# A change to a kernel

A Trainium2 kernel in Tile. Each change is traced through the code before it is run; then its result is given, and at the end why.

## The inputs

From the reference program:

~~~python
kernel_name = 'mk_adj_resnorm_d4_adj_128_9e183b'
~~~

The reference program's inputs, by name, type and shape:

~~~text
x: float32 [2708, 128]
adj: float32 [2708, 2708]
L0_gnn_W1: float32 [128, 128]
L0_gnn_b1: float32 [128]
L0_gnn_W2: float32 [128, 128]
L0_gnn_b2: float32 [128]
L1_gnn_W: float32 [128, 128]
L1_gnn_a: float32 [1, 256]
L2_gnn_W: float32 [128, 128]
L2_gnn_b: float32 [128]
L3_gnn_W: float32 [128, 256]
L3_gnn_b: float32 [128]
~~~

## The kernel

This version passes the check below. Parts that the changes do not touch are left out, as marked.

~~~python
from contextlib import ExitStack
import concourse.bass as bass
import concourse.tile as tile
from concourse import mybir
from concourse.masks import make_identity
from concourse._compat import with_exitstack
F32 = mybir.dt.float32
U32 = mybir.dt.uint32
I32 = mybir.dt.int32
BF16 = mybir.dt.bfloat16
AF = mybir.ActivationFunctionType
ALU = mybir.AluOpType
AX = mybir.AxisListType
P = 128
CW = 512
RES = 6
TOPK = 4
BJ = 62
KC = 126
# ... lines 20 to 24 left out
DEG_EPS = 1e-6
class Due:
    def __init__(self):
        self.n, self.work = 0, []
    def at(self, n, f, *args):
        self.work.append((n, len(self.work), f, args))
        self.work.sort(key=lambda w: w[:2])
    def tick(self):
        self.n += 1
        while self.work and self.work[0][0] <= self.n:
            _, _, f, args = self.work.pop(0)
# ... lines 36 to 56 left out
):
    nc = tc.nc
    N, D = x.shape
    assert D == P
    T = (N + P - 1) // P
# ... lines 62 to 64 left out
    C = len(starts)
    assert N - starts[-1] <= CW
    FULL = N // P
    LAST = N - FULL * P
    S = T - RES
    NB = (N + BJ - 1) // BJ
    NCH = NB // CH
    NQ = NB // 2
    assert NB == NCH * CH == NQ * 2 and NCH >= 8 and 2 * NCH <= 32 and NB * 2 <= P
    HALF = N // 2
    pw = [min(P, N - t * P) for t in range(T)]
    cw = [b - a for a, b in zip(starts, [*starts[1:], N])]
    cols = [slice(a, a + w) for a, w in zip(starts, cw)]
    assert 0 < LAST <= 32
    GROUPS = 3
    def few(c):
        g = c % GROUPS * 32
        return slice(g, g + LAST)
    chunk_tiles = [range(a // P, (a + w + P - 1) // P) for a, w in zip(starts, cw)]
    const = ctx.enter_context(tc.tile_pool(name="const", bufs=1))
    big = ctx.enter_context(tc.tile_pool(name="big", bufs=1))
    stream = ctx.enter_context(tc.tile_pool(name="stream", bufs=3))
    small = ctx.enter_context(tc.tile_pool(name="small", bufs=3))
    psum = ExitStack()
    acc_pool = psum.enter_context(tc.tile_pool(name="acc", bufs=6, space=bass.MemoryType.PSUM))
    mis_pool = psum.enter_context(tc.tile_pool(name="mis", bufs=2, space=bass.MemoryType.PSUM))
    dram = ctx.enter_context(tc.tile_pool(name="dram", bufs=1, space=bass.MemoryType.DRAM))
    def acc_tile():
        return acc_pool.tile([P, CW], F32, tag="acc", name="acc")
    def mis_tile():
        return mis_pool.tile([P, CW], F32, tag="mis", name="mis")
    res = big.tile([P, RES, N], F32, tag="res", name="res")
    if LAST:
        nc.gpsimd.memset(res[:, RES - 1, :], 0.0)
    for _ in range(3):
        strip = stream.tile([P, N], F32, tag="strip", name="strip")
        nc.gpsimd.memset(strip, 0.0)
    xs = big.tile([P, T, D], F32, tag="xs", name="xs")
# ... lines 103 to 105 left out
        t0, t1 = ts[0], min(ts[-1] + 1, FULL)
# ... lines 107 to 109 left out
    ident = const.tile([P, P], F32, tag="ident", name="ident")
# ... lines 111 to 118 left out
        return load_const(bass.AP(tensor=src.tensor, offset=src.offset, ap=[[0, P], [1, cols]]), cols, name)
    hT = big.tile([P, N], F32, tag="hT", name="hT")
    mv = const.tile([P, T, 2], F32, tag="mv", name="mv")
    nc.vector.memset(mv, 1.0)
    def evacuate(n, dst, src):
        if n % 2:
            nc.scalar.copy(dst, src)
        else:
            nc.vector.tensor_copy(dst, src)
    def load_panel(g, c, pool=stream):
        s = pool.tile([P, 4, CW], F32, tag="strip", name="part")
# ... lines 130 to 134 left out
    def spread(rows, engine=None):
        for g in range(1, GROUPS):
            (engine or nc.scalar.copy)(rows[few(g)], rows[few(0)])
    def by_panels(weights, done, tick=None, ready=(), first=None, behind=None):
        ready = list(ready)
        accs = {}
        def product(c, i, src, w):
            lhsT = weights(i)[few(c) if i == FULL else slice(None)]
            start = c not in accs
            if start:
                accs[c] = acc_tile()
            stop = tick is None and i == (FULL if c % GROUPS == 0 else FULL - 1)
            nc.tensor.matmul(accs[c][: lhsT.shape[-1], :w], lhsT=lhsT, rhs=src, start=start, stop=stop)
        for c in range(C):
            w = cw[c]
            for i in [*(first if first and c == 0 else range(FULL)), *([FULL] if c % GROUPS == 0 else [])]:
                if i == FULL:
                    for n in range(c, c + GROUPS):
                        product(n, i, res[few(n), i - S, cols[n]], cw[n])
                    done(c, accs[c])
                    for _ in range(GROUPS if tick is not None else 0):
                        tick()
                    continue
                if i < S:
                    if i % 4 == 0:
                        if ready:
                            part = ready.pop(0)
                        elif behind is not None:
                            with tc.issue_after(behind):
                                part = load_panel(i // 4, c)
                            behind = None
                        else:
                            part = load_panel(i // 4, c)
                    src = part[:, i % 4, :w]
                else:
                    src = res[:, i - S, cols[c]]
                product(c, i, src, w)
                if i == FULL - 1 and c % GROUPS:
                    done(c, accs[c])
                if tick is not None:
                    tick()
    def into_hT(then):
        def done(c, acc):
            nc.scalar.copy(hT[:, cols[c]], acc[:, : cw[c]])
            then(c, chunk_tiles[c])
        return done
    def rows_of(y):
        return lambda i: y[:, i, :]
    def inv_sqrt(dst, src):
        nc.scalar.activation(dst, src, AF.Sqrt)
        nc.vector.reciprocal(dst, dst)
    def scale_rows(dst, src, s, ts):
        t0, t1 = ts[0], ts[-1] + 1
# ... lines 188 to 192 left out
    def normalize(ts, xs):
        t0, t1 = ts[0], ts[-1] + 1
        for t in ts:
            st = small.tile([P, 6], F32, tag="st", name="st")
            nc.vector.bn_stats(st[: pw[t]], xs[: pw[t], t, :])
            nc.vector.bn_aggr(mv[: pw[t], t, :], st[: pw[t]])
        rstd = small.tile([P, 4], F32, tag="rstd", name="rstd")
        nc.vector.tensor_scalar_add(rstd[:, : t1 - t0], mv[:, t0:t1, 1], LN_EPS)
        inv_sqrt(rstd[:, : t1 - t0], rstd[:, : t1 - t0])
        for t in ts:
            nc.vector.tensor_scalar(
                xs[: pw[t], t, :], xs[: pw[t], t, :], mv[: pw[t], t, 0:1], rstd[: pw[t], t - t0 : t - t0 + 1],
                op0=ALU.subtract, op1=ALU.mult,
            )
    def linear(t, wgt):
        po = mis_tile()
        nc.tensor.matmul(po[: pw[t], :D], lhsT=hT[:, t * P : t * P + pw[t]], rhs=wgt, start=True, stop=True)
        return po
    deg = const.tile([P, T], F32, tag="deg", name="deg")
    nc.vector.memset(deg, 1.0)
    dinv = const.tile([P, T], F32, tag="dinv", name="dinv")
    y = big.tile([P, T, D], F32, tag="y", name="y")
    d2inv = const.tile([P, T], F32, tag="d2inv", name="d2inv")
    att1 = ctx.enter_context(tc.tile_pool(name="att1", bufs=1))
    rr = att1.tile([P, T], F32, tag="rr", name="rr")
# ... lines 218 to 220 left out
    f_out = att1.tile([P, T], F32, tag="f_out", name="f_out")
    csort = att1.tile([P, NQ], F32, tag="csort", name="csort")
# ... lines 223 to 230 left out
    def atile(shape, name, dt=F32):
        return att1.tile([P] + shape, dt, tag=name, name=name)
    iota_i = atile([P], "iota_i", I32)
    nc.gpsimd.iota(iota_i, pattern=[[1, P]], base=0, channel_multiplier=0)
    iota = atile([P], "iota")
    nc.vector.tensor_copy(iota, iota_i)
    node_i = atile([T], "node_i", I32)
    nc.gpsimd.iota(node_i, pattern=[[P, T]], base=0, channel_multiplier=1)
# ... lines 239 to 263 left out
    after = atile([T], "after")
# ... lines 265 to 274 left out
    with tc.tile_pool(name="knn", bufs=1) as knn:
# ... lines 276 to 284 left out
        def make_z(ts):
            po = mis_tile()
# ... lines 287 to 301 left out
        def turn_z(c, ts):
            pt = mis_tile()
# ... lines 304 to 306 left out
        def split_norms(c, ts):
            t0, w = ts[0], len(ts)
            parts = small.tile([P, 4, 3], F32, tag="parts", name="parts")
# ... lines 310 to 325 left out
        def add(c, i, src, first=False, last=False):
# ... lines 327 to 330 left out
        def add_group(c, g, part, last=False):
# ... lines 332 to 342 left out
        def finish(c):
# ... lines 344 to 347 left out
            def norms():
                parts = split_norms(c, ts)
                due.at(due.n + 4, turn_norms, c, ts, parts)
            due.at(due.n + 7, norms)
        G = S // 4
        with (
            tc.tile_pool(name="load", bufs=4) as load,
            tc.tile_pool(name="degp", bufs=2) as degp,
            tc.manual_schedule(engines={nc.tensor.engine}),
        ):
            wait = None
            for c in range(C):
                w = cw[c]
                load_x(chunk_tiles[c])
                parts = [load_panel(g, c, load if g < G - 1 else stream) for g in range(G)]
# ... lines 363 to 388 left out
                full = sum(pw[t] == P for t in ts)
# ... lines 390 to 397 left out
                wait = (c, c, parts[c] if c < G else None, c == C - 1)
                if c == C - 2:
# ... lines 400 to 402 left out
                    wl_sb = load_const(w_lap_t, D, "w_lap")
                    wx_sb = load_const(w_cat_t[:D, :], D, "w_cat_x")
                    wh_sb = load_const(w_cat_t[D:, :], D, "w_cat_h")
                    b1_sb = load_rows(b1, D, "b1")
                    b2_sb = load_rows(b2, D, "b2")
                    bl_sb = load_rows(b_lap, D, "b_lap")
                    bc_sb = load_rows(b_cat, D, "b_cat")
# ... lines 410 to 438 left out
        def weigh(ts):
# ... lines 440 to 458 left out
            full = min(t1, FULL)
# ... lines 460 to 468 left out
        with tc.tile_pool(name="keys", bufs=3) as keys:
            for n, t in enumerate([*range(4, S), *range(4), *range(S, T)]):
                p = pw[t]
                z2 = small.tile([P, P], F32, tag="z", name="z2")
                nc.scalar.mul(z2[:, :p], zT[:, t * P : t * P + p], 2.0)
                key = keys.tile([P, N], F32, tag="key", name="key")
                pks = [acc_tile() for _ in range(C)]
                def norms(c):
                    cs = cols[c]
                    nc.tensor.matmul(pks[c][:p, : cw[c]], lhsT=ones3[:, :p], rhs=nsq3[:, cs], start=True, stop=False)
                if n:
                    for c in range(C):
                        norms(c)
                for c in range(C) if n else (5, 3, 2, 4, 1, 0):
                    if not n:
                        norms(c)
                    cs = cols[c]
                    nc.tensor.matmul(pks[c][:p, : cw[c]], lhsT=z2[:, :p], rhs=zT[:, cs], start=False, stop=True)
                    nc.scalar.copy(key[:p, cs], pks[c][:p, : cw[c]])
                nc.vector.max(near[:p, t, :], key[:p])
                nc.vector.max_index(where[:p, t, :], near[:p, t, :], key[:p])
                if t == T - 6:
                    weigh(range(0, T - 5))
                if t == T - 3:
                    weigh(range(T - 5, T - 2))
# ... lines 494 to 500 stand in the diff
    late = ExitStack()
    got_pool = late.enter_context(tc.tile_pool(name="got", bufs=16, side="right"))
    near_sum_pool = late.enter_context(tc.tile_pool(name="near_sum", bufs=1, side="right"))
    sum_pool = late.enter_context(tc.tile_pool(name="sum", bufs=1, side="right"))
    near_sum = near_sum_pool.tile([P, T, D], F32, tag="near_sum", name="near_sum")
    def sum_near(t):
        p = pw[t]
        g = near_sum[:p, t, :]
        for k in range(TOPK):
            got = got_pool.tile([P, D], F32, tag="got", name="got")
            nc.gpsimd.indirect_dma_start(
                out=got[:p, :], out_offset=None, in_=y2_rows[:, :],
                in_offset=bass.IndirectOffsetOnAxis(ap=where[:p, t, k : k + 1], axis=0),
                bounds_check=N - 1, oob_is_err=False,
# ... lines 515 to 517 left out
            else:
                nc.vector.scalar_tensor_tensor(
                    g, got[:p], sim[:p, t, k : k + 1], g, op0=ALU.mult, op1=ALU.add
                )
    def add_near(c, acc):
        ts = chunk_tiles[c]
# ... lines 524 to 538 left out
    def norm0(ts):
        po = mis_tile()
# ... lines 541 to 552 left out
    def turn(c):
        pt = mis_tile()
# ... lines 555 to 557 left out
        xTs[c] = sum_pool.tile([P, CW], F32, tag="xT", name="xT", bufs=3)
        nc.scalar.copy(xTs[c][:, : cw[c]], pt[:, : cw[c]])
    def find_c(c):
# ... lines 561 to 563 left out
        for t in chunk_tiles[c]:
            p, o = pw[t], t * P - starts[c]
            own = small.tile([P, P], F32, tag="junk", name="own")
# ... lines 567 to 570 left out
    def times_w(c, t):
        p, o = pw[t], t * P - starts[c]
        po = mis_tile()
# ... lines 574 to 595 left out
            junk = sum_pool.tile([P, N], BF16, tag="copy", name="junk")
# ... lines 597 to 605 left out
    at = due.at
# ... lines 607 to 609 left out
    def end_pass2(c, acc):
        n = max(due.n + 1, near_at[chunk_tiles[c][-1]] + 3)
        ts = chunk_tiles[c]
# ... lines 613 to 632 left out
        else:
# ... lines 634 to 648 left out
            for k, t in enumerate(ts):
                at(n + 11 + k, compare, t)
                at(n + 11 + k, times_w, c, t)
                at(n + 11 + k, rank_rows, t)
                at(n + 14 + k, rank_columns, t)
    with tc.manual_schedule(engines={nc.tensor.engine, nc.vector.engine, nc.scalar.engine}):
        by_panels(
            rows_of(y2), end_pass2, due.tick, ready, [*range(S - 4), *range(S, T - 2), *range(S - 4, S), T - 2], written
# ... lines 657 to 659 left out
    sums = ExitStack()
    more_pool = sums.enter_context(tc.tile_pool(name="more", bufs=2, side="right"))
    ready = [load_panel(g, 0, more_pool if (g + 1) % 5 > 2 else stream) for g in range(S // 4)]
    ready.append(load_panel(0, 1))
    lwx = ctx.enter_context(tc.tile_pool(name="lwx", bufs=1))
    val_q = lwx.tile([P, T, 3, NQ], F32, tag="xws", name="val_q")
    val_b = lwx.tile([P, T, 3, NB], F32, tag="lw", name="val_b")
    lc_pool = sums.enter_context(tc.tile_pool(name="lc", bufs=1))
    lc = lc_pool.tile([P, T, 32], F32, tag="lc", name="lc")
    with tc.tile_pool(name="rank", bufs=1) as rank:
        def rtile(shape, name, dt=F32):
            return rank.tile([P] + shape, dt, tag=name, name=name)
        order = ExitStack()
        order.enter_context(tc.manual_schedule(engines={nc.tensor.engine, nc.vector.engine, nc.scalar.engine}))
# ... lines 674 to 681 stand in the diff
                    nc.tensor.transpose(ps[:, k - o : k - o + P], col[:, k // P : k // P + 1].to_broadcast([P, P]), ident)
                nc.scalar.activation(row[:, o:e], ps[:, : e - o], AF.Exp, scale=0.99)
        nc.gpsimd.dma_start(
            xw_rows[: FULL * P, :].rearrange("(t p) d -> p t d", p=P), xwe[:, :FULL, :D]
        )
        nc.gpsimd.dma_start(xw_rows[FULL * P :, :], xwe[:LAST, FULL, :D])
        nc.vector.memset(lc[:, :, 2 * NCH :], 0.0)
        neg_r = rtile([T], "neg_r")
        nc.vector.tensor_scalar_mul(neg_r, rr, -1.0)
# ... lines 691 to 695 left out
        lp = pw[T - 1]
        nc.vector.tensor_add(rk_f[:lp, T - 1 :], after[:lp, T - 1 :], rows_m[:lp, T - 1 :])
        def pick_c(ranks, name):
            n = ranks.shape[-1]
            first = big.tile([P, n, T], F32, tag="hT", name=name)
            grid = [P, n, T]
            nc.vector.tensor_tensor(
                first, rk_f[:, None, :].to_broadcast(grid), ranks[:, :, None].to_broadcast(grid), op=ALU.is_equal
# ... lines 704 to 721 left out
        b_j = rtile([T], "b_j")
# ... lines 723 to 725 left out
        whole(b_j, rk_f, BJ)
        turn_of(s_j, b_j, chain)
        whole(tile_j, s_j, 2)
        nc.vector.scalar_tensor_tensor(b_j, b_j, -float(BJ), rk_f, op0=ALU.mult, op1=ALU.add)
        nc.vector.scalar_tensor_tensor(b_j, s_j, float(BJ + 2), b_j, op0=ALU.mult, op1=ALU.add)
        nc.vector.scalar_tensor_tensor(b_j, tile_j, -float(P), b_j, op0=ALU.mult, op1=ALU.add)
        nc.vector.tensor_scalar_add(b_j, b_j, 2.0)
# ... lines 733 to 737 left out
        nc.vector.tensor_tensor(
            cut, c_cut[:, None, :].to_broadcast(grid), neg_r[:, :, None].to_broadcast(grid), op=ALU.is_ge
        )
        lc_v = lc[:, :, : 2 * NCH].rearrange("p t (a v) -> p t a v", v=2)
        nc.vector.tensor_mul(lc_v[:, :, :, 0], cut, e_r[:, :, None].to_broadcast(grid))
        nc.vector.scalar_tensor_tensor(
            lc_v[:, :, :, 1], cut, 0.5, f_r[:, :, None].to_broadcast(grid), op0=ALU.is_lt, op1=ALU.mult
        )
# ... lines 746 to 766 stand in the diff
        nc.vector.tensor_tensor(
            in_q, tile_j[:, :, None].to_broadcast(grid_q), iota[:, None, :NQ].to_broadcast(grid_q), op=ALU.is_equal
# ... lines 769 to 777 stand in the diff
            nc.gpsimd.memset(xws, 0.0)
            nc.scalar.activation(g_col, csort, AF.Exp, scale=0.99)
            nc.scalar.activation(g_inv, csort, AF.Exp, scale=-0.99)
            return xws
        blk = rtile([T], "blk")
        blk_b = rtile([T], "blk_b", BF16)
        in_b = rtile([T, NB], "in_b", BF16)
        half_t = (T + 1) // 2
        halves = [(0, half_t), (half_t, T)]
        def find_blocks():
            c_edge = to_all(c_part)
            for t0, t1 in halves:
                n = t1 - t0
                ge = rtile([half_t, NB - 1], "ge")
                nc.vector.tensor_tensor(
                    ge[:, :n, :], c_edge[:, None, 1:NB].to_broadcast([P, n, NB - 1]),
                    neg_r[:, t0:t1, None].to_broadcast([P, n, NB - 1]), op=ALU.is_ge,
                )
                nc.vector.tensor_reduce(blk[:, t0:t1], ge[:, :n, :], AX.X, ALU.add)
                nc.vector.tensor_add(blk_b[:, t0:t1], blk[:, t0:t1], dead[:, t0:t1])
            for t0, t1 in halves:
                n = t1 - t0
                nc.vector.tensor_tensor(
                    in_b[:, t0:t1, :], blk_b[:, t0:t1, None].to_broadcast([P, n, NB]),
                    iota_b[:, None, :].to_broadcast([P, n, NB]), op=ALU.is_equal,
                )
            nc.vector.scalar_tensor_tensor(f_out, deg, 0.0, f_r, op0=ALU.is_gt, op1=ALU.mult)
            nc.vector.tensor_scalar_mul(f_out, f_out, -1.0)
        neg_e = rtile([T], "neg_e")
        def find_values():
            nc.vector.tensor_scalar_mul(neg_e, e_r, -1.0)
            for n, v in enumerate((node_oob, neg_e, f_r)):
                nc.vector.tensor_mul(val_b[:, :, n, :], in_b, v[:, :, None].to_broadcast([P, T, NB]))
        counts = wide.tile([P, 2, T, NB], F32, tag="wide", name="counts")
        totals, place = counts[:, 0], counts[:, 1]
        def count():
            for t0, t1 in halves:
                rhs = in_b[:, t0:t1, :].rearrange("p t b -> p (t b)")
                for dst, lhs in ((totals, ones_b), (place, upper_b)):
                    ps = mis_tile()
                    nc.tensor.matmul(ps[:, : (t1 - t0) * NB], lhsT=lhs, rhs=rhs, start=True, stop=True)
                    nc.scalar.copy(dst[:, t0:t1, :].rearrange("p t b -> p (t b)"), ps[:, : (t1 - t0) * NB])
        pos = rtile([T], "pos")
        def find_places():
            for t in range(1, T):
                nc.vector.tensor_add(totals[:, t, :], totals[:, t - 1, :], totals[:, t, :])
            nc.vector.reduce_max(cnt_max, totals[:, T - 1, :], AX.X)
            nc.vector.tensor_copy(flag, cnt_max)
# ... lines 826 to 834 stand in the diff
                nc.vector.tensor_scalar(
                    slot_i[h].rearrange("p (m chain) -> p m chain", m=CH), in_turn[:, 0], 2.0, 2.0 * OOB + h,
                    op0=ALU.mult, op1=ALU.add,
                )
            for n, (v, at) in enumerate(((slot_e, KC), (slot_f, KC + 1))):
                nc.vector.tensor_scalar_add(
                    v.rearrange("p (m chain) -> p m chain", m=CH), in_turn[:, n + 1], ident[:, at : at + 1]
                )
                nc.vector.tensor_copy(lw[:, :, n], v)
            return lw
        def weights(lw, g_row, blocks):
            for s in blocks:
                for b in (s, s + 1):
                    w, g = lw[:, b, 2:], g_row[:, b * (BJ + 2) + 2 : (b + 1) * (BJ + 2)]
                    if b % 2:
                        nc.vector.tensor_scalar(
                            w, g, slot_e[:, b : b + 1], slot_f[:, b : b + 1], op0=ALU.mult, op1=ALU.add
                        )
                    else:
                        nc.scalar.activation(w, g, AF.Relu, scale=slot_e[:, b : b + 1], bias=slot_f[:, b : b + 1])
                if s % 8 == 6 or s == NB - 2:
                    half = lw[:, s // 8 * 8 + 1 : s + 2 : 2, 2:]
                    nc.vector.tensor_scalar_max(half, half, 0.0)
        carry = big.tile([P, NQ * P], F32, tag="y", name="carry")
# ... lines 859 to 861 left out
        def find_sel():
            nc.vector.tensor_add(plain, ident[:, 0:2], ident[:, BJ + 2 : BJ + 4])
            nc.vector.tensor_add(plain[:, 1:2], plain[:, 0:1], plain[:, 1:2])
            nc.vector.tensor_scalar(plain[:, 0:1], plain[:, 1:2], -1.0, 1.0, op0=ALU.mult, op1=ALU.add)
            nc.vector.tensor_add(fold, ident[:, : 2 * NCH], ident[:, 32 : 32 + 2 * NCH])
            for g in (64, 96):
                nc.vector.tensor_add(fold, fold, ident[:, g : g + 2 * NCH])
            nc.vector.memset(sel, 0.0)
            nc.vector.tensor_copy(
                sel.rearrange("p (a v) -> p a v", v=2 * CH)[:, :, :2], fold.rearrange("p (a v) -> p a v", v=2)
            )
        sums_of, begun = {}, set()
        def part_sum(c, i, g, src, rows=slice(None), last=False):
            if c not in sums_of:
                sums_of[c] = acc_tile()
            nc.tensor.matmul(
                sums_of[c][32 * g : 32 * g + 32, : cw[c]], lhsT=lc[rows, i, :], rhs=src,
                start=(c, g) not in begun, stop=last,
            )
            begun.add((c, g))
        def end_sums(c):
            w = cw[c]
            tot = rank.tile([P, CW], F32, tag="tot", name="tot")
            nc.scalar.copy(tot[:, :w], sums_of[c][:, :w])
            ps = mis_tile()
            nc.tensor.matmul(ps[: 2 * NB, :w], lhsT=sel, rhs=tot[:, :w], start=True, stop=True)
# ... lines 888 to 893 stand in the diff
                if i0 < S:
                    n = c * G + i0 // 4
                    part = ready[n] if n < len(ready) else load_next(n)
                for i in range(i0, min(i0 + 4, FULL)):
                    src = part[:, i % 4, :w] if i < S else res[:, i - S, cols[c]]
# ... lines 899 to 924 stand in the diff
        nc.gpsimd.indirect_dma_start(
            out=xws[:, q, :], out_offset=None, in_=xw_rows[:, :],
            in_offset=bass.IndirectOffsetOnAxis(ap=row_j[:, q : q + 1], axis=0), bounds_check=N - 1, oob_is_err=False,
        )
    def invert(w, num, pool, bufs):
        inv = pool.tile([P, w], F32, tag=f"inv{w}", name="inv", bufs=bufs)
        nc.scalar.activation(inv, num[:, :w], AF.Ln, scale=plain[:, 0:1], bias=plain[:, 1:2])
        nc.scalar.activation(inv, inv, AF.Exp, scale=-1.0)
        return inv
    def mix_1(w, num, inv, pool):
        err = pool.tile([P, w], F32, tag=f"err{w}", name="err")
        nc.vector.tensor_mul(err, inv, num[:, :w])
        return err
    def mix_2(inv, err):
        nc.vector.scalar_tensor_tensor(inv, err, 2.0, inv, op0=ALU.subtract, op1=ALU.mult)
    def mix_3(w, q, inv, col):
        nc.vector.scalar_tensor_tensor(
            inv, gb[:, col : col + w], g_inv[:, q : q + 1], inv, op0=ALU.max, op1=ALU.mult
        )
    def add_up(w, q, inv, haccs):
        for o in range(0, w, CW):
            e = min(w, o + CW)
# ... lines 947 to 950 left out
    psum.close()
    adj_half = adjT.rearrange("n (h k) -> (n h) k", h=2)
    WIDE = 2 * CW
    NARROW = HALF - WIDE
    assert 0 < NARROW <= CW
    def block(s):
        return s % NCH * CH + s // NCH
    steps = [(h, q) for h in range(2) for q in range(NQ)]
    rows = {}
    def load(i):
        h, q = steps[i]
        rows[i] = stream.tile([P, 2, HALF], F32, tag="strip", name="rows")
        for n in range(2):
            nc.gpsimd.indirect_dma_start(
                out=rows[i][:KC, n, :], out_offset=None, in_=adj_half[:, :],
                in_offset=bass.IndirectOffsetOnAxis(ap=slot_i[h][:KC, 2 * q + n : 2 * q + n + 1], axis=0),
                bounds_check=2 * N - 1, oob_is_err=False,
            )
            b = block(2 * q + n)
            nc.sync.dma_start(
                rows[i][KC : KC + 2, n, :], carry[2 * b : 2 * b + 2, h * HALF : (h + 1) * HALF]
            )
        if h == 0:
# ... lines 974 to 980 stand in the diff
        ):
            nc.scalar.preload_act_table_set("natural_log_exp_and_others")
            for q in range(NQ):
                ps = dps.tile([P, 3 * CW], F32, tag="num", name="ps")
                nc.tensor.transpose(ps[:, :P], csort[:, q : q + 1].to_broadcast([P, P]), ident)
                nc.scalar.activation(carry[:, q * P : (q + 1) * P], ps[:, :P], AF.Exp, scale=0.99)
            for h in range(2):
                hacc = dps.tile([P, 3 * CW], F32, tag="hacc", name="hacc")
                for q in range(NQ):
                    num = dps.tile([P, 3 * CW], F32, tag="num", name="num")
                    for i in range(T):
                        wts = dense.tile([P, P], F32, tag="wts", name="wts", bufs=2)
                        nc.vector.tensor_scalar(
                            wts[: pw[i]], carry[: pw[i], q * P : (q + 1) * P],
                            e_r[: pw[i], i : i + 1], f_r[: pw[i], i : i + 1], op0=ALU.mult, op1=ALU.max,
                        )
                        s = stream.tile([P, HALF], F32, tag="strip", name="part")
                        nc.sync.dma_start(s[: pw[i]], adjT[i * P : i * P + pw[i], h * HALF : (h + 1) * HALF])
                        for c0 in range(0, HALF, CW):
                            c1 = min(HALF, c0 + CW)
                            nc.tensor.matmul(
                                num[:, c0:c1], lhsT=wts[: pw[i]], rhs=s[: pw[i], c0:c1],
                                start=(i == 0), stop=(i == T - 1),
                            )
                    if h == 0:
                        gather_xw(q)
                        nc.scalar.mul(xws[:, q, :], xws[:, q, :], g_col[:, q : q + 1])
                    inv = invert(HALF, num, dense, 1)
                    mix_2(inv, mix_1(HALF, num, inv, dense))
# ... lines 1010 to 1016 stand in the diff
        ):
            nc.scalar.preload_act_table_set("natural_log_exp_and_others")
            nums, invs, haccs = {}, {}, {}
            pieces = {"wide": (0, WIDE, 2), "narrow": (WIDE, NARROW, 1)}
            def find_num(i, piece):
                q, (c0, w, bufs) = steps[i][1], pieces[piece]
                num = nums[i, piece] = ops.tile([P, w], F32, tag=f"num{w}", name="num", bufs=bufs)
                for o in range(0, w, CW):
                    e = min(w, o + CW)
                    for n in range(2):
                        nc.tensor.matmul(
                            num[n * (BJ + 2) : (n + 1) * (BJ + 2), o:e], lhsT=lw[:, 2 * q + n, :],
                            rhs=rows[i][:, n, c0 + o : c0 + e], start=True, stop=True,
                        )
            def find_inv(i, piece):
                invs[i, piece] = invert(pieces[piece][1], nums[i, piece], own, 3)
            def keep(i, piece, err):
                (h, q), (c0, w, _) = steps[i], pieces[piece]
                for n in range(2):
                    b = block(2 * q + n) + 1
                    if b % CH:
                        o = h * HALF + c0
                        nc.sync.dma_start(
                            carry[2 * b : 2 * b + 2, o : o + w], err[n * (BJ + 2) : n * (BJ + 2) + 2, :]
                        )
            def add(i):
                h, q = steps[i]
                if q == 0:
                    haccs[h] = ops.tile([P, 3 * CW], F32, tag="hacc", name="hacc")
                for piece, (c0, w, _) in pieces.items():
                    add_up(w, q, invs[i, piece], haccs[h][:, c0 : c0 + w])
            engines = {nc.tensor, nc.vector, nc.scalar, nc.sync, nc.gpsimd}
            with tc.manual_schedule(engines={e.engine for e in engines}):
                load(0)
                load(1)
                find_num(0, "wide")
                find_inv(0, "wide")
                for i, (h, q) in enumerate(steps):
                    if i + 2 < len(steps):
                        load(i + 2)
                    find_num(i, "narrow")
                    if i + 1 < len(steps):
                        find_num(i + 1, "wide")
                    if i:
                        add(i - 1)
                    find_inv(i, "narrow")
                    if i + 1 < len(steps):
                        find_inv(i + 1, "wide")
                    if h == 0:
                        nc.scalar.mul(xws[:, q, :], xws[:, q, :], g_col[:, q : q + 1])
                    if (h, q) == (1, 0):
                        nc.scalar.copy(mT[:, :HALF], haccs[0][:, :HALF])
                    errs = {}
                    for piece, (c0, w, _) in pieces.items():
                        errs[piece] = mix_1(w, nums[i, piece], invs[i, piece], own)
                        keep(i, piece, errs[piece])
                    for piece in pieces:
                        mix_2(invs[i, piece], errs[piece])
                    for piece, (c0, w, _) in pieces.items():
# ... lines 1076 to 1143 stand in the diff
    from concourse.bass_utils import run_bass_kernel_spmd
    ins = [
        ("x", inputs["x"]),
        ("adjT", np.asarray(inputs["adj"]).T),
        ("w1", inputs["L0_gnn_W1"]),
        ("b1", inputs["L0_gnn_b1"]),
        ("w2", inputs["L0_gnn_W2"]),
        ("b2", inputs["L0_gnn_b2"]),
# ... lines 1152 to 1160 left out
    for name, a in ins:
        a = np.ascontiguousarray(a)
        arrays[f"in_{name}"] = a
        args.append(nc.dram_tensor(f"in_{name}", a.shape, mybir.dt.from_np(a.dtype), kind="ExternalInput").ap())
    shape = arrays["in_x"].shape
    args.append(nc.dram_tensor("out_0", shape, F32, kind="ExternalOutput").ap())
# ... lines 1167 to 1170 left out
~~~

## The check

Each version is built for the chip and then run in the instruction-level simulator with its race detector on. The run must end, and the outputs must be finite and agree with the reference within bounds. A version can fail by a data race, a semaphore race, a deadlock, NaN or inf, wrong values, a read of memory that it has not written, or a refusal by the build. The simulator fills memory that was never written with NaN and refuses most reads of bytes that still belong to an earlier tile. Tile gives a tile its slot at its first write; tiles of one tag take their slots in the order in which the code first writes them, while other ready work may be reordered; a deadlock over slots is found when the kernel is built. The race detector takes semaphore waits and drains, with what follows from them, as order. Queue order serves between TensorE's matmuls and transposes, except in the row-tile case below; on another engine it does not order a compute instruction's write after an earlier compute instruction's read, whatever the distance. It also counts as data races, when nothing orders them, two engines on one PSUM bank and 32-partition quadrant, reads included; two matmuls from different row tiles of one tiling mode into one bank and quadrant; and two Pool instructions in which different Q7 cores both read or both write the same 16 partitions, the cores being counted from each operand's start partition. A wait on an engine's compute instruction covers its earlier compute instructions. Most reads of SBUF or PSUM bytes last written under another tensor's name are refused, padding included.

## Change 1, to the kernel above

~~~diff
--- before.py
+++ after.py
@@ -494,7 +494,8 @@
             written = weigh(range(T - 2, T))
     psum.close()
     acc_pool = psum.enter_context(tc.tile_pool(name="acc1", bufs=3, space=bass.MemoryType.PSUM))
-    mis_pool = psum.enter_context(tc.tile_pool(name="mis1", bufs=4, space=bass.MemoryType.PSUM))
+    mis_pool = psum.enter_context(tc.tile_pool(name="mis1", bufs=3, space=bass.MemoryType.PSUM))
+    js_pool = psum.enter_context(tc.tile_pool(name="places", bufs=1, space=bass.MemoryType.PSUM))
     rk_pool = psum.enter_context(tc.tile_pool(name="rk", bufs=1, space=bass.MemoryType.PSUM))
     wide = ctx.enter_context(tc.tile_pool(name="wide", bufs=1))
     xwe = wide.tile([P, T, D + 1], F32, tag="wide", name="xwe")
@@ -674,8 +675,8 @@
         nc.vector.tensor_copy(rr, xwe[:, :, D])
         nc.scalar.activation(e_r, rr, AF.Exp)
         nc.scalar.activation(f_r, rr, AF.Exp, scale=0.01)
-        def on_all(row, col):
-            for o in range(0, row.shape[-1], CW):
+        def on_all(row, col, n0=0, n1=NQ):
+            for o in range(n0 * P, min(n1 * P, row.shape[-1]), CW):
                 e = min(row.shape[-1], o + CW)
                 ps = mis_tile()
                 for k in range(o, e, P):
@@ -746,21 +747,23 @@
         spread(lc[:, FULL, :])
         c_part = pick_c(edge, "first")
         parts = [(t, min(t + 6, T)) for t in range(0, T, 6)]
-        def into_places(out, at, values):
+        def ones_at(at, n):
+            t0, t1 = parts[n]
+            w = t1 - t0
+            hot = hot_in[:, n % 3 * 6 * P : (n % 3 * 6 + w) * P].rearrange("p (t k) -> p t k", k=P)
+            nc.vector.tensor_tensor(
+                hot, iota[:, None, :].to_broadcast([P, w, P]), at[:, t0:t1, None].to_broadcast([P, w, P]),
+                op=ALU.is_equal,
+            )
+            return hot
+        def into_places(out, hot, values, n):
             width = values.shape[-1] * values.shape[-2]
-            for t0, t1 in parts:
-                n = t1 - t0
-                hot = hot_in[:, t0 // 6 % 3 * 6 * P : (t0 // 6 % 3 + 1) * 6 * P].rearrange("p (t k) -> p t k", k=P)
-                nc.vector.tensor_tensor(
-                    hot[:, :n, :], iota[:, None, :].to_broadcast([P, n, P]),
-                    at[:, t0:t1, None].to_broadcast([P, n, P]), op=ALU.is_equal,
-                )
-                for t in range(t0, t1):
-                    nc.tensor.matmul(
-                        out[:, :width], lhsT=hot[: pw[t], t - t0, :],
-                        rhs=values[: pw[t], t, :, :].rearrange("p a b -> p (a b)"),
-                        start=(t == 0), stop=(t == T - 1),
-                    )
+            t0, t1 = parts[n]
+            for t in range(t0, t1):
+                nc.tensor.matmul(
+                    out[:, :width], lhsT=hot[: pw[t], t - t0, :],
+                    rhs=values[: pw[t], t, :, :].rearrange("p a b -> p (a b)"), start=(t == 0), stop=(t == T - 1),
+                )
         hot_in = big.tile([P, N], F32, tag="hT", name="hot_in")
         in_q = val_q[:, :, 2, :]
         grid_q = [P, T, NQ]
@@ -769,9 +772,7 @@
         )
         for n, v in enumerate((node_oob, cc)):
             nc.vector.tensor_mul(val_q[:, :, n, :], in_q, v[:, :, None].to_broadcast(grid_q))
-        def ranked():
-            js = mis_tile()
-            into_places(js, b_j, val_q[:, :, :2, :])
+        def ranked(js):
             nc.vector.tensor_scalar_add(row_j, js[:, :NQ], float(OOB))
             nc.vector.tensor_copy(csort, js[:, NQ : 2 * NQ])
             xws = lwx.tile([P, NQ, D], F32, tag="xws", name="xws")
@@ -826,9 +827,7 @@
             nc.vector.tensor_add(place[:, 1:, :], place[:, 1:, :], totals[:, : T - 1, :])
             nc.vector.tensor_mul(place, place, in_b)
             nc.vector.tensor_reduce(pos, place, AX.X, ALU.add)
-        def listed():
-            sl = mis_tile()
-            into_places(sl, pos, val_b)
+        def listed(sl):
             lw = lwx.tile([P, NB, BJ + 2], F32, tag="lw", name="lw")
             in_turn = sl[:, : 3 * NB].rearrange("p (v chain m) -> p v m chain", v=3, m=CH)
             for h in range(2):
@@ -888,6 +887,45 @@
             nc.scalar.copy(carry[: 2 * NB, cols[c]], ps[: 2 * NB, :w])
         def load_next(n):
             return load_panel(n % G, n // G, more_pool if (n + 1) % 5 > 2 else stream)
+        work = {}
+        def between(c, i0):
+            if (c, i0) == (0, 8):
+                find_sel()
+                find_blocks()
+                work["hot"] = [ones_at(b_j, n) for n in range(3)]
+                find_values()
+            if (c, i0) == (0, 20):
+                count()
+                work["js"] = js_pool.tile([P, CW], F32, tag="places", name="js")
+                into_places(work["js"], work["hot"][0], val_q[:, :, :2, :], 0)
+                work["hot"].append(ones_at(b_j, 3))
+                find_places()
+            if c == 1 and i0 < 12:
+                n = i0 // 4 + 1
+                into_places(work["js"], work["hot"][n], val_q[:, :, :2, :], n)
+            if (c, i0) == (1, 8):
+                work["hot"] = [ones_at(pos, n) for n in range(3)]
+                work["xws"] = ranked(work["js"])
+                work["sl"] = js_pool.tile([P, CW], F32, tag="places", name="sl")
+            if (c, i0) == (1, 20):
+                into_places(work["sl"], work["hot"][0], val_b, 0)
+                work["hot"].append(ones_at(pos, 3))
+                work["g_row"] = wide.tile([P, NQ * P], F32, tag="wide", name="g_row")
+                on_all(work["g_row"], csort, 0, 4)
+            if c == 2 and i0 < 16:
+                if i0 < 12:
+                    into_places(work["sl"], work["hot"][i0 // 4 + 1], val_b, i0 // 4 + 1)
+                n0 = (4, 12, 20, NQ)[i0 // 4]
+                on_all(work["g_row"], csort, n0, n0 + 8)
+            if (c, i0) == (2, 8):
+                work["lw"] = listed(work["sl"])
+            if (c, i0) == (3, 4):
+                work["gb"] = big.tile([P, N], F32, tag="hT", name="gb")
+                on_all(work["gb"], rr, 0, 12)
+            if (c, i0) == (3, 8):
+                on_all(work["gb"], rr, 12, T)
+            if (c, i0) in ((2, 20), (3, 20), (4, 20)):
+                weights(work["lw"], work["g_row"], range((c - 2) * 16, min((c - 1) * 16, NB), 2))
         for c in range(C):
             w = cw[c]
             for i0 in range(0, FULL, 4):
@@ -899,26 +937,11 @@
                     part_sum(c, i, i % 4, src, last=i + 4 >= FULL and (i % 4 or c % GROUPS) > 0)
                 if i0 == 0 and c:
                     end_sums(c - 1)
-                if (c, i0) == (0, 8):
-                    find_sel()
-                    find_blocks()
-            if c % GROUPS == 0:
-                for n in range(c, c + GROUPS):
-                    part_sum(n, FULL, 0, res[few(n), FULL - S, cols[n]], few(n), last=n == c)
-            if c == 0:
-                count()
-                xws = ranked()
-                find_values()
-                find_places()
-            if c == 1:
-                g_row = wide.tile([P, NQ * P], F32, tag="wide", name="g_row")
-                on_all(g_row, csort)
-            if c == 2:
-                lw = listed()
-                gb = big.tile([P, N], F32, tag="hT", name="gb")
-                on_all(gb, rr)
-            if 2 <= c < C - 1:
-                weights(lw, g_row, range((c - 2) * 16, min((c - 1) * 16, NB), 2))
+                if i0 + 4 >= FULL and c % GROUPS == 0:
+                    for n in range(c, c + GROUPS):
+                        part_sum(n, FULL, 0, res[few(n), FULL - S, cols[n]], few(n), last=n == c)
+                between(c, i0)
+        xws, lw, gb = work["xws"], work["lw"], work["gb"]
         end_sums(C - 1)
         order.close()
     def gather_xw(q):
@@ -974,7 +997,7 @@
             gather_xw(q)
     mT = wide.tile([P, N], F32, tag="wide", name="mT")
     over = nc.values_load(flag[0:1, 0:1], min_val=0, max_val=N)
-    with tc.If(over > KC) as full:
+    def dense_layer():
         with (
             tc.tile_pool(name="dense", bufs=1) as dense,
             tc.tile_pool(name="dps", bufs=1, space=bass.MemoryType.PSUM) as dps,
@@ -1010,7 +1033,7 @@
                     mix_3(HALF, q, inv, h * HALF)
                     add_up(HALF, q, inv, hacc)
                 nc.scalar.copy(mT[:, h * HALF : (h + 1) * HALF], hacc[:, :HALF])
-    with full.Else():
+    def block_layer():
         with (
             tc.tile_pool(name="own", bufs=2) as own,
             tc.tile_pool(name="ops", bufs=1, space=bass.MemoryType.PSUM) as ops,
@@ -1076,68 +1099,78 @@
                         mix_3(w, q, invs[i, piece], h * HALF + c0)
                 add(len(steps) - 1)
                 nc.scalar.copy(mT[:, HALF:], haccs[1][:, :HALF])
-    acc_pool = ctx.enter_context(tc.tile_pool(name="acc2", bufs=3, space=bass.MemoryType.PSUM))
-    mis_pool = ctx.enter_context(tc.tile_pool(name="mis2", bufs=5, space=bass.MemoryType.PSUM))
-    hT = big.tile([P, N], F32, tag="hT", name="hT")
-    mixed = big.tile([P, T, D], F32, tag="y", name="mixed")
-    for t in range(T):
-        p = pw[t]
-        pt = mis_tile()
-        nc.tensor.transpose(pt[:p, :D], mT[:, t * P : t * P + p], ident)
-        nc.vector.tensor_scalar_mul(mixed[:p, t, :], pt[:p, :D], f_out[:p, t : t + 1])
-    spread(mixed[:, FULL, :])
-    nc.vector.tensor_scalar_add(dinv, deg, DEG_EPS)
-    inv_sqrt(dinv, dinv)
-    y3 = wide.tile([P, T, D], F32, tag="wide", name="y3")
-    def end_layer1(c, ts):
-        for t in ts:
+    def two_layers(arm):
+        nonlocal acc_pool, mis_pool, hT
+        acc_pool = arm.enter_context(tc.tile_pool(name="acc2", bufs=3, space=bass.MemoryType.PSUM))
+        mis_pool = arm.enter_context(tc.tile_pool(name="mis2", bufs=5, space=bass.MemoryType.PSUM))
+        hT = big.tile([P, N], F32, tag="hT", name="hT")
+        mixed = big.tile([P, T, D], F32, tag="y", name="mixed")
+        for t in range(T):
             p = pw[t]
             pt = mis_tile()
-            nc.tensor.transpose(pt[:p, :D], hT[:, t * P : t * P + p], ident)
-            nc.vector.tensor_add(xs[:p, t, :], xs[:p, t, :], pt[:p, :D])
-        normalize(ts, xs)
-        for t in ts:
-            nc.scalar.mul(y3[: pw[t], t, :], xs[: pw[t], t, :], dinv[: pw[t], t : t + 1])
-            if t == FULL:
-                spread(y3[:, t, :])
-            nc.gpsimd.tensor_add(xs[: pw[t], t, :], xs[: pw[t], t, :], bl_sb[: pw[t]])
-    by_panels(rows_of(mixed), into_hT(end_layer1))
-    own3 = big.tile([P, T, D], F32, tag="y", name="own3")
-    def end_layer2(c, ts):
-        for t in ts:
+            nc.tensor.transpose(pt[:p, :D], mT[:, t * P : t * P + p], ident)
+            nc.vector.tensor_scalar_mul(mixed[:p, t, :], pt[:p, :D], f_out[:p, t : t + 1])
+        spread(mixed[:, FULL, :])
+        nc.vector.tensor_scalar_add(dinv, deg, DEG_EPS)
+        inv_sqrt(dinv, dinv)
+        y3 = wide.tile([P, T, D], F32, tag="wide", name="y3")
+        def end_layer1(c, ts):
+            for t in ts:
+                p = pw[t]
+                pt = mis_tile()
+                nc.tensor.transpose(pt[:p, :D], hT[:, t * P : t * P + p], ident)
+                nc.vector.tensor_add(xs[:p, t, :], xs[:p, t, :], pt[:p, :D])
+            normalize(ts, xs)
+            for t in ts:
+                nc.scalar.mul(y3[: pw[t], t, :], xs[: pw[t], t, :], dinv[: pw[t], t : t + 1])
+                if t == FULL:
+                    spread(y3[:, t, :])
+                nc.gpsimd.tensor_add(xs[: pw[t], t, :], xs[: pw[t], t, :], bl_sb[: pw[t]])
+        by_panels(rows_of(mixed), into_hT(end_layer1))
+        own3 = big.tile([P, T, D], F32, tag="y", name="own3")
+        def end_layer2(c, ts):
+            for t in ts:
+                p = pw[t]
+                po = linear(t, wl_sb)
+                nc.vector.scalar_tensor_tensor(
+                    xs[:p, t, :], po[:p, :D], dinv[:p, t : t + 1], xs[:p, t, :], op0=ALU.mult, op1=ALU.add
+                )
+            normalize(ts, xs)
+            if ts[-1] == FULL:
+                spread(xs[:, FULL, :])
+        by_panels(rows_of(y3), into_hT(end_layer2))
+        for t in range(T):
             p = pw[t]
-            po = linear(t, wl_sb)
-            nc.vector.scalar_tensor_tensor(
-                xs[:p, t, :], po[:p, :D], dinv[:p, t : t + 1], xs[:p, t, :], op0=ALU.mult, op1=ALU.add
-            )
-        normalize(ts, xs)
-        if ts[-1] == FULL:
-            spread(xs[:, FULL, :])
-    by_panels(rows_of(y3), into_hT(end_layer2))
-    for t in range(T):
-        p = pw[t]
-        pt = mis_tile()
-        nc.tensor.transpose(pt[:, :p], xs[:p, t, :], ident[:p, :p])
-        xT = small.tile([P, P], F32, tag="z", name="xT")
-        nc.scalar.copy(xT[:, :p], pt[:, :p])
-        po = mis_tile()
-        nc.tensor.matmul(po[:p, :D], lhsT=xT[:, :p], rhs=wx_sb, start=True, stop=True)
-        nc.vector.tensor_add(own3[:p, t, :], po[:p, :D], bc_sb[:p])
-    last = wide.tile([P, T, D], F32, tag="wide", name="last")
-    def end_layer3(c, ts):
-        for t in ts:
-            p = pw[t]
-            po = linear(t, wh_sb)
-            nc.vector.tensor_add(own3[:p, t, :], po[:p, :D], own3[:p, t, :])
-            nc.vector.scalar_tensor_tensor(
-                last[:p, t, :], own3[:p, t, :], 0.0, xs[:p, t, :], op0=ALU.max, op1=ALU.add
-            )
-        normalize(ts, last)
-        t0, t1 = ts[0], min(ts[-1] + 1, FULL)
-        nc.sync.dma_start(out[t0 * P : t1 * P, :].rearrange("(t p) d -> p t d", p=P), last[:, t0:t1, :])
-        if t1 <= ts[-1]:
-            nc.sync.dma_start(out[FULL * P :, :], last[:LAST, FULL, :])
-    by_panels(rows_of(xs), into_hT(end_layer3))
+            pt = mis_tile()
+            nc.tensor.transpose(pt[:, :p], xs[:p, t, :], ident[:p, :p])
+            xT = small.tile([P, P], F32, tag="z", name="xT")
+            nc.scalar.copy(xT[:, :p], pt[:, :p])
+            po = mis_tile()
+            nc.tensor.matmul(po[:p, :D], lhsT=xT[:, :p], rhs=wx_sb, start=True, stop=True)
+            nc.vector.tensor_add(own3[:p, t, :], po[:p, :D], bc_sb[:p])
+        last = wide.tile([P, T, D], F32, tag="wide", name="last")
+        def end_layer3(c, ts):
+            for t in ts:
+                p = pw[t]
+                po = linear(t, wh_sb)
+                nc.vector.tensor_add(own3[:p, t, :], po[:p, :D], own3[:p, t, :])
+                nc.vector.scalar_tensor_tensor(
+                    last[:p, t, :], own3[:p, t, :], 0.0, xs[:p, t, :], op0=ALU.max, op1=ALU.add
+                )
+            normalize(ts, last)
+            t0, t1 = ts[0], min(ts[-1] + 1, FULL)
+            nc.sync.dma_start(out[t0 * P : t1 * P, :].rearrange("(t p) d -> p t d", p=P), last[:, t0:t1, :])
+            if t1 <= ts[-1]:
+                nc.sync.dma_start(out[FULL * P :, :], last[:LAST, FULL, :])
+        by_panels(rows_of(xs), into_hT(end_layer3))
+    with tc.If(over <= KC) as fits:
+        with ExitStack() as arm:
+            block_layer()
+            two_layers(arm)
+    with fits.Else():
+        with ExitStack() as arm:
+            dense_layer()
+            two_layers(arm)
 def kernel(**inputs):
     import numpy as np
     import concourse.bacc as bacc
~~~

### Trace

1. The hunks, in order.
 - Pools: `mis1` goes from 4 to 3 buffers, and `places` is new with 1.
 - `on_all` gains a block range `n0, n1`.
 - `into_places` is split into `ones_at` (fills `hot_in`) and a one-part matmul.
 - `ranked(js)` and `listed(sl)` take their PSUM tile as an argument.
 - `between(c, i0)` spreads the former end-of-chunk work over the loop; the `FULL` products move to `i0 + 4 >= FULL`.
 - The dense and block layers become functions, and so do the last layers (`two_layers`), with `nonlocal acc_pool, mis_pool, hT`.
 - The condition is inverted to `over <= KC`. Each arm runs its first layer and then `two_layers`. Tags touched there include `hT`, `y`, `wide`, `strip`, `z`, `acc`, `mis`.

2. Shapes. x is float32 [2708, 128], so N = 2708. Six chunks appear in `(5, 3, 2, 4, 1, 0)`, and NB must be even and a multiple of CH. N = 2708 fits: T = 22, FULL = 21, LAST = 20, S = 16, NB = 44, NQ = 22. Then `i0` takes 0, 4, 8, 12, 16, 20, and `parts` is (0,6), (6,12), (12,18), (18,22). The keys in `between` all occur.

3. PSUM room: acc1 3 + mis1 3 + places 1 + rk 1 = 8 banks, which is all of them. Is some mis tile held while three more are written? The printed users (`on_all`, `count`, `end_sums`) each fill a tile and read it at once. Bodies such as `norm0`, `turn` and `times_w` are partly left out, so three buffers cannot be confirmed there.

4. `on_all` by hand. For g_row (2816 columns):
 - (1,20): `0, 4` gives o = 0.
 - (2,0): 4 to 12 gives 512 and 1024.
 - (2,4): 12 to 20 gives 1536 and 2048.
 - (2,8): 20 to 28, clipped to 2816, gives 2560 with e = 2816.
 - (2,12): n0 = 22 gives an empty range.
 
 All columns are written before `weights` at (2,20). For gb (2708 columns), `0, 12` gives 0, 512, 1024 and `12, T` gives 1536, 2048, 2560 with e = 2708. Coverage is complete.

5. The slots of `hot_in`, three of 768 columns, 2304 of 2708.
 - (0,8) fills slots 0, 1, 2 from b_j.
 - (0,20) multiplies part 0, then `ones_at(b_j, 3)` refills slot 0 (w = 4).
 - (1,0), (1,4), (1,8) multiply parts 1, 2, 3.
 - After part 3, (1,8) fills three slots from `pos`, which `find_places` wrote at (0,20).
 - (1,20) uses part 0 and refills slot 0; (2,0), (2,4), (2,8) use parts 1, 2, 3.
 
 Each refill follows the matmul that reads the old contents, and Tile tracks that dependence. The accumulation runs `start=(t == 0)` in part 0 to `stop=(t == T - 1)` in part 3, with no other group in the `places` bank. The PSUM page says `first_mm` clears bits over one bank × quadrants, so the unrelated matmuls between, in other banks, leave the sum alone.

6. Tag order in the rank phase.
 - `places`: js is last read in `ranked` at (1,8); sl is first written at (1,20).
 - `xws`: val_q is last read by part 3 at (1,8), before `nc.gpsimd.memset(xws, 0.0)`.
 - `lw`: val_b is last read by part 3 at (2,8), before the copies in `listed`.
 - `wide`: counts is last read in `find_places` at (0,20); g_row is first written at (1,20).
 - `hT`: hot_in is last read at (2,8); gb is first written at (3,4).
 
 In each case the older tile's last use is written before the newer tile's first write, so no cycle arises here.

7. Moved producers. `find_values` at (0,8) needs in_b, and `find_blocks` runs two lines earlier. `count` at (0,20) needs in_b too. `weights` needs slot_e, slot_f and lw from `listed` at (2,8). The `FULL` products stay after the last `part_sum` of their chunk and before `end_sums(c)` at (c+1, 0). They close.

8. Python scope. `acc_pool`, `mis_pool` and `hT` are locals of the enclosing function, so `nonlocal` is legal, and `mis_tile`, `acc_tile`, `linear` and `into_hT` see the new values. The first arm's PSUM pools are closed by its `ExitStack` before the Else arm's `dps` opens; `ops` is closed before `acc2` opens. Sense: the block layer now runs for `over <= KC`, formerly the Else of `over > KC`. Same choice.

9. Tiles that outlive the If arm. In program text the If arm is traced first: `block_layer()`, `two_layers(arm)`; then Else: `dense_layer()`, `two_layers(arm)`. `mT = wide.tile([P, N], F32, tag="wide", name="mT")` is made once, outside, in `wide` with `bufs=1`. In the If arm `block_layer` writes mT, the transposes read it, then `y3 = wide.tile([P, T, D], F32, tag="wide", name="y3")` is first written by `nc.scalar.mul(y3[...` in `end_layer1`. It needs mT's only slot. Is mT finished by then? At run time, yes. In the trace, no: the Else arm's `dense_layer` writes it again with `nc.scalar.copy(mT[:, h * HALF : (h + 1) * HALF], hacc[:, :HALF])`, and its `two_layers` transposes it.

10. The same question for the other bufs=1 tags in `big`.
 - gb holds `hT`. The If arm's `hT = big.tile(...)` is first written by `nc.scalar.copy(hT[:, cols[c]], ...)`, yet the Else arm still reads gb through `mix_3(HALF, q, inv, h * HALF)`.
 - carry holds `y`. The If arm's `mixed` is first written by the first `tensor_scalar_mul`, yet the Else arm writes carry with `nc.scalar.activation(carry[:, q * P : (q + 1) * P], ...)` and reads it for `wts`.
 
 So three older tiles have accessors after the first write of their successors. The earliest is mixed: it waits for carry's release, which depends on all of carry's accessors, the Else arm's included. An If block is scheduled as a discrete unit, so Else instructions cannot move in front of the If arm's remaining instructions. The If arm waits for a release that only comes after the Else arm: a cycle.

11. Did the earlier version have this? There both arms ended before `mixed`, `hT` and `y3` were taken, so all uses of carry, gb and mT preceded them. Of the pools opened outside them, the arms themselves only recycled `strip`, whose tiles do not cross arms. Nothing printed gives a tile a separate release per arm; if the builder keeps one, the cycle vanishes and the mutually exclusive arms compute correctly.

12. Remaining places: `xs` is updated in place in both arms without changing tile; `small` and `stream` tiles are made and used inside each arm; the `out` stores run in one arm only. No fault there.

13. Weighing: the rank-phase rewrite closes on order and coverage. The decisive fault is slot reuse across arms, mixed against carry first, then hT against gb and y3 against mT. It does not depend on data or schedule and would be met at build as a deadlock over slots. What remains in doubt is per-arm release handling, and the left-out mis users. The forecast is a deadlock found by the build.

Verdict before the run: it deadlocks (chance of passing: 22 in 100).

### Result

The version deadlocked.

~~~text
DeadlockException: Deadlock detected!
Tile part_5325 (needed by I-5326, InstDMACopy from kernel.py::130) is waiting for a slot of tag 'strip' of pool 'stream' (bufs=3); all of that tag's slots are held by part_5306, part_5313, part_5319.
Tile mixed_5233 (needed by I-5236, InstTensorScalarPtr from kernel.py::1112) is waiting for a slot of tag 'y' of pool 'big' (bufs=1); all of that tag's slots are held by carry_3009.
Tile mis_5249 (needed by I-5250, InstMatmult from kernel.py::1111) is waiting for a slot of tag 'mis' (without tag= or offset=, a tile's tag is its name) of pool 'mis2' (bufs=5); all of that tag's slots are held by mis_5234, mis_5237, mis_5240, mis_5243, mis_5246.
If the tiles on a line above must be live at the same time, raise bufs= for their tag or give some of them another tag.
  line 1200, in kernel: with tile.TileContext(nc) as tc:
~~~

## Trying a fix

Step 10 found it: mixed_5233 (I-5236, line 1112) needs tag 'y', bufs=1, held by carry_3009, which the Else arm still uses. The full 'mis' ring (mis_5249, I-5250) and 'strip' ring (part_5325, I-5326) are probably its backlog. Tags 'hT' and 'wide' carry the same slip, per steps 9 and 10.

~~~diff
--- before.py
+++ after.py
@@ -996,5 +996,6 @@
         if h == 0:
             gather_xw(q)
-    mT = wide.tile([P, N], F32, tag="wide", name="mT")
+    shared = wide.tile([P, T, D], F32, tag="wide", name="mT")
+    mT = shared.rearrange("p t d -> p (t d)")[:, :N]
     over = nc.values_load(flag[0:1, 0:1], min_val=0, max_val=N)
     def dense_layer():
@@ -1104,6 +1105,6 @@
         acc_pool = arm.enter_context(tc.tile_pool(name="acc2", bufs=3, space=bass.MemoryType.PSUM))
         mis_pool = arm.enter_context(tc.tile_pool(name="mis2", bufs=5, space=bass.MemoryType.PSUM))
-        hT = big.tile([P, N], F32, tag="hT", name="hT")
-        mixed = big.tile([P, T, D], F32, tag="y", name="mixed")
+        hT = gb
+        mixed = carry[:, : T * D].rearrange("p (t d) -> p t d", d=D)
         for t in range(T):
             p = pw[t]
@@ -1114,5 +1115,5 @@
         nc.vector.tensor_scalar_add(dinv, deg, DEG_EPS)
         inv_sqrt(dinv, dinv)
-        y3 = wide.tile([P, T, D], F32, tag="wide", name="y3")
+        y3 = shared
         def end_layer1(c, ts):
             for t in ts:
@@ -1128,5 +1129,5 @@
                 nc.gpsimd.tensor_add(xs[: pw[t], t, :], xs[: pw[t], t, :], bl_sb[: pw[t]])
         by_panels(rows_of(mixed), into_hT(end_layer1))
-        own3 = big.tile([P, T, D], F32, tag="y", name="own3")
+        own3 = mixed
         def end_layer2(c, ts):
             for t in ts:
@@ -1149,5 +1150,5 @@
             nc.tensor.matmul(po[:p, :D], lhsT=xT[:, :p], rhs=wx_sb, start=True, stop=True)
             nc.vector.tensor_add(own3[:p, t, :], po[:p, :D], bc_sb[:p])
-        last = wide.tile([P, T, D], F32, tag="wide", name="last")
+        last = shared
         def end_layer3(c, ts):
             for t in ts:
~~~

Both arms now write inside the tiles carry, gb and shared, so no arm waits for a slot release in the other arm; Tile orders the overlapping accesses. Each reuse follows the last needed read, and carry's 2816 columns hold T * D. Remaining risks are dependence tracking across arms on shared bytes, a further slot cycle in an unprinted tag, and the rank-phase PSUM rings, which the build has not judged alone. Passing is more likely than not. Chance of passing: 72 in 100.

The patched version passed the check.

The run confirms that the shared tiles remove the slot wait; the patched version was not run on a chip. It cures the fault and keeps `two_layers` in both arms, with no printed overlap given up. No run tested the `gb` or `shared` alias alone.

## Why change 1 failed

A tile's release depends on all its accessors, and an If block is scheduled as a discrete unit; both are rules of Tile. A tile made before the If and still used in the Else arm therefore cannot hand its only slot to a new tile within the first arm. Before the change, `mixed`, `hT` and `y3` were taken after both arms, so every use of the older tiles came first.

On a chip. The build stops while the instructions are being ordered, so no program exists and nothing reaches a chip.

The trace in hindsight. The forecast of a deadlock at build was right. Steps 9 and 10 decided it. The message bears out tag `y`; it does not list `hT` against `gb` or `y3` against `mT`, and since the try mended all three together, no run shows either one alone. The doubt in steps 11 and 13 about a release per arm is settled for `y`: the slot stayed held. Step 7 is wrong that the `FULL` products come after the last `part_sum` of their chunk: that holds only for n = c. For c + 1 and c + 2 they are issued at the end of chunk c, ahead of those chunks' own panels, as before the change. This is harmless, because `start` goes by `begun` and `last` is set there only for n = c. Step 3 left partly printed mis users open. The `mis` line of the message concerns `mis2`, not `mis1`, and the patched version passes with the rank-phase rewrite untouched.

To carry over. When code that takes new tiles is moved into both arms of an If, check each tag they take for tiles made before the If that either arm or later code still uses. If those tiles leave too few slots, reuse one of them, raise `bufs=`, or give the new tile another tag.
